# A change to a kernel

A Trainium2 kernel in Tile for eight cores. Each change is traced through the code before it is run; then its result is given, and at the end why.

## The inputs

From the reference program:

~~~python
kernel_name = 'mk_seq_postln_d1_jaxref_r8_7c2ab9'
~~~

The reference program's inputs, by name, type and shape, before any split over the cores:

~~~text
L0_attn_x: bfloat16 [8, 256, 256]
L0_attn_Wq: bfloat16 [256, 256]
L0_attn_Wk: bfloat16 [64, 256]
L0_attn_Wv: bfloat16 [64, 256]
L0_attn_Wo: bfloat16 [256, 256]
L0_ffn_gate_w: bfloat16 [32, 256]
L0_ffn_w11: bfloat16 [32, 128, 256]
L0_ffn_w33: bfloat16 [32, 128, 256]
L0_ffn_w22: bfloat16 [32, 256, 128]
L0_ffn_sw1: bfloat16 [256, 256]
L0_ffn_sw2: bfloat16 [256, 256]
L0_ffn_sw3: bfloat16 [256, 256]
~~~

## The kernel

This version passes the check below. Lines that stand in the diff are not repeated here, as marked.

~~~python
import math
import ml_dtypes
import numpy as np
import concourse.bass as bass
import concourse.tile as tile
from concourse import mybir
ALL = ("core_a", "core_b", "hbm")
# ... lines 8 to 21 stand in the diff
        "L0_ffn_w11": (ALL, None, None),
# ... lines 23 to 66 stand in the diff
        omine = [cst.tile([128, 256], BF16, name=f"omine{c}") for c in range(2)]
# ... lines 68 to 137 stand in the diff
                    T.transpose(t[:, o:o + 128], w[:, 2 * p + el, dc * 128:(dc + 1) * 128], idb)
# ... lines 139 to 304 stand in the diff
        V.max(out=m8[:], in_=gm[:])
        pen = wk.tile([128, 8], F32, name="pen")
        V.tensor_scalar(out=pen[:], in0=gm[:], scalar1=m8[:, 3:4], scalar2=-1e30, op0=ALU.is_lt, op1=ALU.mult)
        ml = wk.tile([128, 32], F32, name="ml")
        V.tensor_tensor(out=ml[:].rearrange("p (g e) -> p g e", g=8), in0=lg[:].rearrange("p (g e) -> p g e", g=8),
# ... lines 310 to 390 stand in the diff
~~~

## The check

Each version is built for the chip and then run in the instruction-level simulator with its race detector on. The run must end, and the outputs must be finite and agree with the reference within bounds. A version can fail by a data race, a semaphore race, a deadlock, NaN or inf, wrong values, a read of memory that it has not written, or a refusal by the build. The simulator fills memory that was never written with NaN and refuses most reads of bytes that still belong to an earlier tile. Tile gives a tile its slot at its first write; tiles of one tag take their slots in the order in which the code first writes them, while other ready work may be reordered; a deadlock over slots is found when the kernel is built. The race detector takes semaphore waits and drains, with what follows from them, as order. Queue order serves between TensorE's matmuls and transposes, except in the row-tile case below; on another engine it does not order a compute instruction's write after an earlier compute instruction's read, whatever the distance. It also counts as data races, when nothing orders them, two engines on one PSUM bank and 32-partition quadrant, reads included; two matmuls from different row tiles of one tiling mode into one bank and quadrant; and two Pool instructions in which different Q7 cores both read or both write the same 16 partitions, the cores being counted from each operand's start partition. A wait on an engine's compute instruction covers its earlier compute instructions. Most reads of SBUF or PSUM bytes last written under another tensor's name are refused, padding included.

## Change 1, to the kernel above

~~~diff
--- before.py
+++ after.py
@@ -8,14 +8,15 @@
 F32 = mybir.dt.float32
 BF16 = mybir.dt.bfloat16
 F16 = mybir.dt.float16
+U16 = mybir.dt.uint16
 ACT = mybir.ActivationFunctionType
 ALU = mybir.AluOpType
 AX = mybir.AxisListType
 PSUM = bass.MemoryType.PSUM
 H, G, D, S = 16, 4, 16, 256
-NLO = 8
-NEG = -30000.0
+NEG = -1e30
 GROUPS = [list(range(8))]
+NPB = ml_dtypes.bfloat16
 def input_shard_spec():
     return {
         "L0_attn_x": (ALL, None, None),
@@ -23,44 +24,49 @@
         "L0_ffn_w33": (ALL, None, None),
         "L0_ffn_w22": (ALL, None, None),
     }
+def expert_of(m):
+    n, q = m // 4, m % 4
+    p, r = n // 4, n % 4
+    return (2 * r + q // 2) * 4 + 2 * p + q % 2
 def _tables():
-    slopes = (2.0 ** (-8.0 / H)) ** np.arange(1, H + 1)
     p = np.arange(128)[:, None]
     j = np.arange(128)[None, :]
     off = np.sqrt(128.0 + p - j)
-    diag = np.sqrt(np.maximum(p - j, 0))
-    bias = np.zeros((128, H, 256), np.float64)
-    for h in range(H):
-        bias[:, h, :128] = -slopes[h] * off
-        bias[:, h, 128:] = np.where(j <= p, -slopes[h] * diag, NEG)
-    hi = bias.astype(np.float16)
-    lo = (bias - hi.astype(np.float64))[:, :NLO].astype(np.float16)
+    diag = np.where(j <= p, np.sqrt(np.maximum(p - j, 0)), 0)
+    dist = np.concatenate([off, diag], axis=1)
+    hi = np.zeros((128, 4, 256), NPB)
+    lo = np.zeros((128, 4, 256), NPB)
+    for k in range(4):
+        b = -(2.0 ** (-(k + 1) / 2)) * dist
+        hi[:, k] = b.astype(NPB)
+        lo[:, k] = (b - hi[:, k].astype(np.float64)).astype(NPB)
+        hi[:, k, 128:] = np.where(j <= p, hi[:, k, 128:].astype(np.float64), NEG).astype(NPB)
+    tab = np.stack([hi, lo], axis=1).reshape(128, -1).view(np.uint16)
     eye = np.eye(128)
-    idents = np.concatenate(
-        [eye.astype(ml_dtypes.bfloat16).view(np.uint16), eye.astype(np.float16).view(np.uint16)], axis=1
-    )
-    row = np.arange(128) % 64
-    qm = -(row >= 32).astype(np.float32)
-    km = -((row // 16) % 2).astype(np.float32)
-    masks = np.stack([qm, km], axis=1).astype(np.float32)
-    sel = np.zeros((32, 32, 128), np.float32)
-    for e in range(32):
-        sel[e, e] = 1.0
-    return hi, lo, idents, masks, sel.astype(ml_dtypes.bfloat16)
+    qm = -(np.arange(128) % 32 >= 16).astype(np.float32)
+    ids = np.concatenate(
+        [eye.astype(NPB).view(np.uint16), eye.astype(np.float16).view(np.uint16),
+         np.stack([qm, qm], axis=1).astype(np.float32).view(np.uint16)], axis=1)
+    sel = np.zeros((128, 8, 128), np.float32)
+    for rnd in range(2):
+        for k in range(4):
+            for q in range(4):
+                sel[32 * k + expert_of(16 * rnd + 4 * k + q), 4 * rnd + q] = 1.0
+    return tab, ids, sel.astype(NPB).reshape(128, -1)
 def kernel(tc, ins, outs):
     nc = tc.nc
-    out = outs[0]
-    hi, lo, idents, masks, sel = _tables()
-    c_bias = nc.inline_tensor(hi.reshape(128, -1), name="c_bias")
-    c_lo = nc.inline_tensor(lo.reshape(128, -1), name="c_lo")
-    c_id = nc.inline_tensor(idents, name="c_id")
-    c_mask = nc.inline_tensor(masks, name="c_mask")
-    c_sel = nc.inline_tensor(sel.reshape(32, -1), name="c_sel")
+    tab, ids, sel = _tables()
+    consts = dict(
+        tab=nc.inline_tensor(tab, name="c_tab"),
+        ids=nc.inline_tensor(np.ascontiguousarray(ids), name="c_ids"),
+        sel=nc.inline_tensor(sel, name="c_sel"),
+    )
     with (
         tc.tile_pool(name="cst", bufs=1) as cst,
         tc.tile_pool(name="wk", bufs=2) as wk,
-        tc.tile_pool(name="big", bufs=3, space=PSUM) as big,
-        tc.tile_pool(name="yp", bufs=1, space=PSUM) as yp,
+        tc.tile_pool(name="psa", bufs=3, space=PSUM) as psa,
+        tc.tile_pool(name="pss", bufs=1, space=PSUM) as pss,
+        tc.tile_pool(name="psy", bufs=1, space=PSUM) as psy,
     ):
         mine = [cst.tile([128, 1536], BF16, name=f"mine{p}") for p in range(2)]
         every = [cst.tile([128, 8, 1536], BF16, name=f"every{p}") for p in range(2)]
@@ -68,70 +74,122 @@
         oall = [cst.tile([128, 8, 256], BF16, name=f"oall{c}") for c in range(2)]
         with tc.collective(
             replica_groups=GROUPS, shared_outs=[t[:] for t in every + oall], sems=4
-        ) as cc:
-            _body(tc, nc, ins, out, cst, wk, big, yp, cc, mine, every, omine, oall,
-                  c_bias, c_lo, c_id, c_mask, c_sel)
-def _body(tc, nc, ins, out, cst, wk, big, yp, cc, mine, every, omine, oall,
-          c_bias, c_lo, c_id, c_mask, c_sel):
-    V, A, P, T = nc.vector, nc.scalar, nc.gpsimd, nc.tensor
-    def load(shape, dt, name, src, eng):
-        t = cst.tile(shape, dt, name=name)
-        eng.dma_start(out=t[:], in_=src)
-        return t
-    rows = lambda a: a.rearrange("(c p) d -> p c d", p=128)
-    xs = load([128, 2, 256], BF16, "xs", rows(ins["L0_attn_x"][0, :, :]), nc.sync)
-    ids = load([128, 256], mybir.dt.uint16, "ids", c_id[:, :], nc.scalar)
-    wq = load([128, 2, 256], BF16, "wq", rows(ins["L0_attn_Wq"][:, :]), nc.sync)
-    wkv = cst.tile([128, 256], BF16, name="wkv")
-    nc.scalar.dma_start(out=wkv[0:64, :], in_=ins["L0_attn_Wk"][:, :])
-    nc.sync.dma_start(out=wkv[64:128, :], in_=ins["L0_attn_Wv"][:, :])
-    msk = load([128, 2], F32, "msk", c_mask[:, :], nc.scalar)
-    w11 = load([128, 4, 256], BF16, "w11", ins["L0_ffn_w11"].rearrange("e i d -> i e d"), nc.sync)
-    w33 = load([128, 4, 256], BF16, "w33", ins["L0_ffn_w33"].rearrange("e i d -> i e d"), nc.gpsimd)
-    w22 = load([128, 4, 2, 128], BF16, "w22", ins["L0_ffn_w22"].rearrange("e (c p) i -> p e c i", p=128), nc.sync)
-    bias = load([128, H, 256], F16, "bias", c_bias[:, :].rearrange("p (h k) -> p h k", h=H), nc.scalar)
-    blo = load([128, NLO, 256], F16, "blo", c_lo[:, :].rearrange("p (h k) -> p h k", h=NLO), nc.gpsimd)
-    wo = load([128, 2, 256], BF16, "wo", rows(ins["L0_attn_Wo"][:, :]), nc.sync)
-    gw = load([32, 256], BF16, "gw", ins["L0_ffn_gate_w"][:, :], nc.gpsimd)
-    sw1 = load([128, 2, 256], BF16, "sw1", rows(ins["L0_ffn_sw1"][:, :]), nc.sync)
-    sw3 = load([128, 2, 256], BF16, "sw3", rows(ins["L0_ffn_sw3"][:, :]), nc.gpsimd)
-    sw2 = load([128, 2, 256], BF16, "sw2", rows(ins["L0_ffn_sw2"][:, :]), nc.sync)
-    sl = load([32, 32, 128], BF16, "sl", c_sel[:, :].rearrange("p (e k) -> p e k", e=32), nc.gpsimd)
-    idb = ids[:, 0:128].bitcast(BF16)
-    idh = ids[:, 128:256].bitcast(F16)
-    nhalf = cst.tile([128, 1], F32, name="nhalf")
-    P.memset(nhalf[:], -0.5)
-    def ps(shape, dt):
-        return big.tile(shape, dt, name="ps", tag="ps")
-    xT = cst.tile([128, 2, 256], BF16, name="xT")
-    t = ps([128, 2, 256], BF16)
-    for dc in range(2):
+        ) as cc, tc.manual_schedule():
+            Body(tc, nc, ins, outs[0], cst, wk, psa, pss, psy, cc, mine, every, omine, oall, consts).run()
+class Body:
+    def __init__(self, tc, nc, ins, out, cst, wk, psa, pss, psy, cc, mine, every, omine, oall, consts):
+        self.__dict__.update(locals())
+    def a(self, shape, dt):
+        return self.psa.tile(shape, dt, name="pa", tag="pa")
+    def s(self, shape, dt):
+        return self.pss.tile(shape, dt, name="pb", tag="pb")
+    def y(self, shape, dt):
+        return self.psy.tile(shape, dt, name="py", tag="py")
+    def loads(self):
+        nc, cst, ins, consts = self.nc, self.cst, self.ins, self.consts
+        def load(shape, dt, name, src, eng):
+            t = cst.tile(shape, dt, name=name)
+            eng.dma_start(out=t[:], in_=src)
+            return t
+        rows = lambda a: a.rearrange("(c p) d -> p c d", p=128)
+        self.xs = load([128, 2, 256], BF16, "xs", rows(ins["L0_attn_x"][0, :, :]), nc.sync)
+        ids = load([128, 260], U16, "ids", consts["ids"][:, :], nc.scalar)
+        self.wq = load([128, 2, 256], BF16, "wq", rows(ins["L0_attn_Wq"][:, :]), nc.sync)
+        self.wkv = cst.tile([128, 256], BF16, name="wkv")
+        nc.scalar.dma_start(out=self.wkv[0:64, :], in_=ins["L0_attn_Wk"][:, :])
+        nc.sync.dma_start(out=self.wkv[64:128, :], in_=ins["L0_attn_Wv"][:, :])
+        self.tab = load([128, 2, 4, 256], BF16, "tab", consts["tab"].bitcast(BF16)[:, :].rearrange("p (l j k) -> p l j k", l=2, j=4), nc.scalar)
+        self.w33 = load([128, 4, 256], BF16, "w33", ins["L0_ffn_w33"].rearrange("e i d -> i e d"), nc.gpsimd)
+        self.w11 = load([128, 4, 256], BF16, "w11", ins["L0_ffn_w11"].rearrange("e i d -> i e d"), nc.sync)
+        self.w22 = load([128, 4, 2, 128], BF16, "w22", ins["L0_ffn_w22"].rearrange("e (c p) i -> p e c i", p=128), nc.scalar)
+        self.wo = load([128, 2, 256], BF16, "wo", rows(ins["L0_attn_Wo"][:, :]), nc.gpsimd)
+        self.sw1 = load([128, 2, 256], BF16, "sw1", rows(ins["L0_ffn_sw1"][:, :]), nc.gpsimd)
+        self.sw3 = load([128, 2, 256], BF16, "sw3", rows(ins["L0_ffn_sw3"][:, :]), nc.gpsimd)
+        self.sw2 = load([128, 2, 256], BF16, "sw2", rows(ins["L0_ffn_sw2"][:, :]), nc.gpsimd)
+        self.gw = load([32, 256], BF16, "gw", ins["L0_ffn_gate_w"][:, :], nc.gpsimd)
+        self.sel = load([128, 8, 128], BF16, "sel", consts["sel"][:, :].rearrange("p (e k) -> p e k", e=8), nc.gpsimd)
+        self.idb = ids[:, 0:128].bitcast(BF16)
+        self.idh = ids[:, 128:256].bitcast(F16)
+        self.qm = ids[:, 256:258].bitcast(F32)
+    def consts_and_warmup(self):
+        nc, cst = self.nc, self.cst
+        nc.scalar.preload_act_table(ACT.Exp)
+        z = cst.tile([128, 512], BF16, name="zero")
+        nc.vector.memset(z[:], 0.0)
+        t = self.y([128, 512], F32)
+        for _ in range(6):
+            nc.tensor.matmul(t[:], z[:, 0:128], z[:], start=True, stop=True)
+        self.nhalf = cst.tile([128, 1], F32, name="nhalf")
+        nc.gpsimd.memset(self.nhalf[:], -0.5)
+        self.idg = [self.idb]
+        for g in range(1, 4):
+            t = cst.tile([128, 128], BF16, name=f"idg{g}")
+            nc.gpsimd.tensor_scalar(out=t[:], in0=self.idb, scalar1=float(4.0 ** -g), scalar2=None, op0=ALU.mult)
+            self.idg.append(t[:])
+    def prep(self):
+        nc, cst = self.nc, self.cst
+        T, V, A = nc.tensor, nc.vector, nc.scalar
+        idb = self.idb
+        self.xT = cst.tile([128, 2, 256], BF16, name="xT")
+        t = self.s([128, 2, 256], BF16)
+        for dc in range(2):
+            for c in range(2):
+                T.transpose(t[:, dc, c * 128:(c + 1) * 128], self.xs[:, c, dc * 128:(dc + 1) * 128], idb)
+        V.tensor_copy(self.xT[:], t[:])
+        self.wkx = cst.tile([128, 2, 4, 8, 16], BF16, name="wkx")
+        self.wvT = cst.tile([128, 2, 64], BF16, name="wvT")
+        t = self.a([128, 2, 128], BF16)
+        for dc in range(2):
+            T.transpose(t[:, dc, :], self.wkv[:, dc * 128:(dc + 1) * 128], idb)
+        tq = self.a([128, 2, 256], BF16)
+        for dc in range(2):
+            for c in range(2):
+                T.transpose(tq[:, dc, c * 128:(c + 1) * 128], self.wq[:, c, dc * 128:(dc + 1) * 128], idb)
+        for dc in range(2):
+            V.tensor_copy(self.wkx[:, dc], t[:, dc, 0:64].rearrange("p (g x) -> p g x", g=4).unsqueeze(2).to_broadcast([128, 4, 8, 16]))
+        self.wqx = cst.tile([128, 2, 16, 2, 16], BF16, name="wqx")
+        src = tq[:].rearrange("p dc (h x) -> p dc h x", h=16)
+        A.mul(self.wqx[:, :, :, 0, :], src, 0.25)
+        V.tensor_scalar(out=self.wqx[:, :, :, 1, :], in0=src, scalar1=0.25, scalar2=None, op0=ALU.mult)
+        A.copy(self.wvT[:], t[:, :, 64:128])
+        self.qA = [cst.tile([128, 4, 128], BF16, name=f"qA{c}") for c in range(2)]
+        self.kH = cst.tile([128, 4, 256], BF16, name="kH")
+        self.kL = cst.tile([128, 4, 256], BF16, name="kL")
+        self.va = cst.tile([128, 2, 4, 33], BF16, name="va")
+        V.memset(self.va[:, :, :, 16:17], 1.0)
+    def project(self, c):
+        nc, xT = self.nc, self.xT
+        T, V, A = nc.tensor, nc.vector, nc.scalar
+        cs = slice(c * 128, (c + 1) * 128)
+        t = self.a([128, 2, 4, 128], F32)
+        for g in range(4):
+            for dc in range(2):
+                T.matmul(t[:, 0, g, :], self.wkx[:, dc, g].rearrange("p r x -> p (r x)"), xT[:, dc, cs], start=dc == 0, stop=dc == 1)
+        for g in range(4):
+            for dc in range(2):
+                T.matmul(t[:, 1, g, :], self.wqx[:, dc, 4 * g:4 * g + 4].rearrange("p h c x -> p (h c x)"), xT[:, dc, cs], start=dc == 0, stop=dc == 1)
+        yield
+        A.copy(self.kH[:, :, cs], t[:, 0])
+        V.tensor_sub(self.kL[:, :, cs], t[:, 0], self.kH[:, :, cs])
+        yield
+        hiq = self.wk.tile([128, 4, 128], BF16, name="hiq")
+        A.copy(hiq[:], t[:, 1])
+        V.scalar_tensor_tensor(out=self.qA[c][:], in0=hiq[:], scalar=self.qm, in1=t[:, 1], op0=ALU.mult, op1=ALU.add)
+        yield
+    def values(self):
+        nc = self.nc
+        t = self.s([128, 2, 64], F32)
         for c in range(2):
-            T.transpose(t[:, dc, c * 128:(c + 1) * 128], xs[:, c, dc * 128:(dc + 1) * 128], idb)
-    V.tensor_copy(xT[:], t[:])
-    wqT = cst.tile([128, 2, 256], BF16, name="wqT")
-    wkvT = cst.tile([128, 2, 128], BF16, name="wkvT")
-    t = ps([128, 2, 256], BF16)
-    for dc in range(2):
-        for c in range(2):
-            T.transpose(t[:, dc, c * 128:(c + 1) * 128], wq[:, c, dc * 128:(dc + 1) * 128], idb)
-    A.mul(wqT[:], t[:], 0.25)
-    t = ps([128, 2, 128], BF16)
-    for dc in range(2):
-        T.transpose(t[:, dc, :], wkv[:, dc * 128:(dc + 1) * 128], idb)
-    V.tensor_copy(wkvT[:], t[:])
-    wqx = cst.tile([128, 2, 8, 2, 4, 16], BF16, name="wqx")
-    wkx = cst.tile([128, 2, 4, 2, 4, 16], BF16, name="wkx")
-    for dc in range(2):
-        for c in range(4):
-            src = wqT[:, dc, :].rearrange("p (j h x) -> p (j h) x", j=8, h=2).unsqueeze(2).to_broadcast([128, 16, 4, 16])
-            dst = wqx[:, dc].rearrange("p j h c x -> p (j h) c x")
-        V.tensor_copy(dst, src)
-        srck = wkvT[:, dc, 0:64].rearrange("p (g x) -> p g x", g=4).unsqueeze(2).to_broadcast([128, 4, 8, 16])
-        V.tensor_copy(wkx[:, dc].rearrange("p g h c x -> p g (h c) x"), srck)
-    def shard_piece(p):
-        t = ps([128, 1536], BF16)
-        for i, w in enumerate((w11, w33)):
+            for dc in range(2):
+                nc.tensor.matmul(t[:, c, :], self.xT[:, dc, c * 128:(c + 1) * 128], self.wvT[:, dc, :], start=dc == 0, stop=dc == 1)
+        v = t[:].rearrange("p c (g x) -> p c g x", g=4)
+        nc.vector.tensor_copy(self.va[:, :, :, 0:16], v)
+        nc.vector.tensor_sub(self.va[:, :, :, 17:33], v, self.va[:, :, :, 0:16])
+    def shard_piece(self, p):
+        nc, idb = self.nc, self.idb
+        T = nc.tensor
+        t = self.a([128, 1536], BF16)
+        for i, w in enumerate((self.w11, self.w33)):
             for el in range(2):
                 for dc in range(2):
                     o = i * 512 + el * 256 + dc * 128
@@ -139,166 +197,134 @@
         for el in range(2):
             for c in range(2):
                 o = 1024 + el * 256 + c * 128
-                T.transpose(t[:, o:o + 128], w22[:, 2 * p + el, c, :], idb)
-        V.tensor_copy(mine[p][:, 0:768], t[:, 0:768])
-        A.copy(mine[p][:, 768:1536], t[:, 768:1536])
-        return cc.remote_dma_broadcast_einops(
-            every[p][:], mine[p][:], remote_sem=cc.sems[p], repeat="R p c -> S p R c")
-    incs = []
-    qT = [None, None]
-    kT = [None, None]
-    va = [None, None]
-    def project(c):
-        ts_ = slice(c * 128, (c + 1) * 128)
-        qT[c] = cst.tile([128, 8, 128], BF16, name=f"qT{c}")
-        kT[c] = cst.tile([128, 4, 128], BF16, name=f"kT{c}")
-        va[c] = cst.tile([128, 4, 33], BF16, name=f"va{c}")
-        t = ps([128, 8, 128], F32)
-        for j in range(8):
-            for dc in range(2):
-                T.matmul(t[:, j, :], wqx[:, dc, j].rearrange("p h c x -> p (h c x)"), xT[:, dc, ts_], start=dc == 0, stop=dc == 1)
-        hiq = wk.tile([128, 8, 128], BF16, name="hiq")
-        A.copy(hiq[:], t[:])
-        V.scalar_tensor_tensor(out=qT[c][:], in0=hiq[:], scalar=msk[:, 0:1], in1=t[:], op0=ALU.mult, op1=ALU.add)
-        t = ps([128, 6, 128], F32)
-        for g in range(4):
-            for dc in range(2):
-                T.matmul(t[:, g, :], wkx[:, dc, g].rearrange("p h c x -> p (h c x)"), xT[:, dc, ts_], start=dc == 0, stop=dc == 1)
-        hik = wk.tile([128, 4, 128], BF16, name="hik")
-        A.copy(hik[:], t[:, 0:4, :])
-        V.scalar_tensor_tensor(out=kT[c][:], in0=hik[:], scalar=msk[:, 1:2], in1=t[:, 0:4, :], op0=ALU.mult, op1=ALU.add)
-        for dc in range(2):
-            T.matmul(t[:, 4, 0:64], xT[:, dc, ts_], wkvT[:, dc, 64:128], start=dc == 0, stop=dc == 1)
-        vp = t[:, 4, 0:64].rearrange("p (g x) -> p g x", g=4)
-        V.memset(va[c][:, :, 32:33], 1.0)
-        V.tensor_copy(va[c][:, :, 0:16], vp)
-        V.tensor_sub(va[c][:, :, 16:32], vp, va[c][:, :, 0:16])
-    project(0)
-    incs.append(shard_piece(0))
-    project(1)
-    incs.append(shard_piece(1))
-    pT = [None, None]
-    def scores(c):
+                T.transpose(t[:, o:o + 128], self.w22[:, 2 * p + el, c, :], idb)
+        yield
+        m = self.mine[p]
+        nc.vector.tensor_copy(m[:, 0:1024], t[:, 0:1024])
+        nc.scalar.copy(m[:, 1024:1536], t[:, 1024:1536])
+        self.incs.append(self.cc.remote_dma_broadcast_einops(
+            self.every[p][:], m[:], remote_sem=self.cc.sems[p], repeat="R p c -> S p R c"))
+        yield
+    def scores(self, c, sset):
+        T = self.nc.tensor
+        n = 4 if c == 0 else 2
+        w = 128 * (c + 1)
+        ks = slice(128, 256) if c == 0 else slice(0, 256)
+        kk = slice(0, 128) if c == 0 else slice(0, 256)
+        tiles = [self.a([128, 2, n, w], F32) for _ in range(2)]
+        bank = lambda j: tiles[j // 2][:, j % 2]
+        for i in range(n):
+            g = sset * n + i
+            for l in range(2 if g < 3 else 1):
+                for j in range(4):
+                    T.matmul(bank(j)[:, i, :], self.idg[g], self.tab[:, l, j, ks], start=(i == 0 and l == 0), stop=False)
+        for i in range(n):
+            g = sset * n + i
+            for l, k in enumerate((self.kH, self.kL)):
+                for j in range(4):
+                    r = slice(32 * j, 32 * j + 32)
+                    T.matmul(bank(j)[:, i, :], self.qA[c][r, g, :], k[r, g, kk], start=False, stop=(i == n - 1 and l == 1))
+        return bank
+    def softmax(self, c, sset, bank, evac_act):
+        nc = self.nc
+        T, V, A = nc.tensor, nc.vector, nc.scalar
+        n = 4 if c == 0 else 2
         nk = c + 1
-        nb = 8 // nk
-        pt = [cst.tile([128, H, 128], F16, name=f"pT{c}_{k}") for k in range(nk)]
-        nmax = cst.tile([128, H], F32, name=f"nmax{c}")
-        for b in range(H // nb):
-            s = ps([128, 2, nb // 2, nk * 128], F32)
-            ksl = slice(128, 256) if c == 0 else slice(0, 256)
-            for par in range(2):
-                hsl = slice(b * nb + par, (b + 1) * nb, 2)
-                low = b * nb < NLO
-                T.matmul(s[:, par], idh, bias[:, hsl, ksl], start=True, stop=False)
-                if low:
-                    T.matmul(s[:, par], idh, blo[:, hsl, ksl], start=False, stop=False)
-            for i in range(nb // 2):
-                for par in range(2):
-                    h = b * nb + 2 * i + par
-                    r = slice(64 * par, 64 * par + 64)
-                    for k in range(nk):
-                        T.matmul(s[:, par, i, k * 128:(k + 1) * 128], qT[c][r, h // 2, :], kT[k][r, h // 4, :],
-                                 start=False, stop=(i == nb // 2 - 1 and k == nk - 1))
-            nm = nmax[:, b * nb:(b + 1) * nb]
-            V.tensor_reduce(out=nm.rearrange("p (a i) -> p a i", a=2), in_=s[:], axis=AX.X, op=ALU.max, negate=True)
-            pr = wk.tile([128, nb, nk * 128], F16, name="pr", tag="pr")
-            for i in range(nb // 2):
-                for par in range(2):
-                    A.activation(out=pr[:, 2 * i + par, :], in_=s[:, par, i, :], func=ACT.Exp,
-                                 bias=nm[:, par * (nb // 2) + i:par * (nb // 2) + i + 1], scale=1.0)
-            tp = ps([128, nk, nb, 128], F16)
-            for i in range(nb):
-                for k in range(nk):
-                    T.transpose(tp[:, k, i, :], pr[:, i, k * 128:(k + 1) * 128], idh)
+        late = None
+        for j in range(4):
+            nm = self.wk.tile([128, n], F32, name="nm", bufs=4)
+            V.tensor_reduce(out=nm[:], in_=bank(j), axis=AX.X, op=ALU.max, negate=True)
+            yield
+            pr = self.wk.tile([128, n, nk, 128], F16, name="pr", bufs=3)
+            for i in range(n):
+                A.activation(out=pr[:, i].rearrange("p k q -> p (k q)"), in_=bank(j)[:, i, :], func=ACT.Exp, bias=nm[:, i:i + 1], scale=1.0)
+            if late is not None:
+                self.p_out(c, sset, *late, evac_act)
+            late = (j, pr)
+            yield
+        self.p_out(c, sset, *late, evac_act)
+        yield
+    def p_out(self, c, sset, j, pr, evac_act):
+        n, nk = (4, 1) if c == 0 else (2, 2)
+        tp = self.y([128, n, nk, 128], F16)
+        for i in range(n):
             for k in range(nk):
-                V.tensor_copy(pt[k][:, b * nb:(b + 1) * nb, :], tp[:, k])
-        pT[c] = pt
-    x1f = [None, None]
-    x1T = [None, None]
-    cb = [None, None]
-    woT = cst.tile([128, 2, 256], BF16, name="woT")
-    t = ps([128, 2, 256], BF16)
-    for kc in range(2):
-        for dc in range(2):
-            T.transpose(t[:, kc, dc * 128:(dc + 1) * 128], wo[:, dc, kc * 128:(kc + 1) * 128], idb)
-    A.copy(woT[:], t[:])
-    s1T = cst.tile([128, 2, 2, 256], BF16, name="s1T")
-    s2T = cst.tile([128, 2, 256], BF16, name="s2T")
-    gwT = cst.tile([128, 2, 32], BF16, name="gwT")
-    def prep_shared():
-        t = ps([128, 7, 256], BF16)
-        for w, sw in enumerate((sw1, sw3)):
-            for dc in range(2):
-                for ic in range(2):
-                    T.transpose(t[:, 2 * w + dc, ic * 128:(ic + 1) * 128], sw[:, ic, dc * 128:(dc + 1) * 128], idb)
-        for ic in range(2):
-            for dc in range(2):
-                T.transpose(t[:, 4 + ic, dc * 128:(dc + 1) * 128], sw2[:, dc, ic * 128:(ic + 1) * 128], idb)
-        for dc in range(2):
-            T.transpose(t[:, 6, dc * 32:(dc + 1) * 32], gw[:, dc * 128:(dc + 1) * 128], idb[0:32, 0:32])
-        A.copy(s1T[:].rearrange("p w c i -> p (w c) i"), t[:, 0:4, :])
-        V.tensor_copy(s2T[:], t[:, 4:6, :])
-        V.tensor_copy(gwT[:], t[:, 6, 0:64].rearrange("p (c e) -> p c e", c=2))
-    def rstd_of(mv):
-        ve = wk.tile([128, 1], F32, name="ve")
-        V.tensor_scalar(out=ve[:], in0=mv[:, 1:2], scalar1=1e-5, scalar2=None, op0=ALU.add)
-        rs = wk.tile([128, 1], F32, name="rs")
-        P.tensor_tensor(out=rs[:], in0=ve[:], in1=nhalf[:], op=ALU.pow)
+                self.nc.tensor.transpose(tp[:, i, k, :], pr[:, i, k, :], self.idh)
+        dst = self.pT[c][:, j, n * sset:n * sset + n]
+        if evac_act:
+            self.nc.scalar.copy(dst, tp[:])
+        else:
+            self.nc.vector.tensor_copy(dst, tp[:])
+    def rstd_of(self, mv):
+        ve = self.wk.tile([128, 1], F32, name="ve")
+        self.nc.vector.tensor_scalar(out=ve[:], in0=mv[:, 1:2], scalar1=1e-5, scalar2=None, op0=ALU.add)
+        rs = self.wk.tile([128, 1], F32, name="rs")
+        self.nc.gpsimd.tensor_tensor(out=rs[:], in0=ve[:], in1=self.nhalf[:], op=ALU.pow)
         return rs
-    def finish_attn(c):
-        o = ps([128, 2, 8, 64], F32)
+    def chain(self, c):
+        nc, wk, cst, idb = self.nc, self.wk, self.cst, self.idb
+        T, V, A = nc.tensor, nc.vector, nc.scalar
+        o = self.s([128, H, 17], F32)
         for h in range(H):
             for k in range(c + 1):
-                T.matmul(o[:, h // 8, h % 8, 0:33], pT[c][k][:, h, :], va[k][:, h // 4, :], start=k == 0, stop=k == c)
-        ov = o[:].rearrange("p a b x -> p (a b) x")
+                pt = self.pT[c][:, h % 4, h // 4, k, :]
+                T.matmul(o[:, h, :], pt, self.va[:, k, h // 4, 0:17], start=(h == 0 and k == 0), stop=False)
+                T.matmul(o[:, h, 0:16], pt, self.va[:, k, h // 4, 17:33], start=False, stop=(h == H - 1 and k == c))
+        yield
         rs = wk.tile([128, H], F32, name="rsum")
-        V.reciprocal(rs[:], ov[:, :, 32])
-        oc = wk.tile([128, H, 16], F32, name="oc")
-        V.tensor_reduce(out=oc[:], in_=ov[:, :, 0:32].rearrange("p h (l x) -> p h x l", l=2), axis=AX.X, op=ALU.add)
+        V.reciprocal(rs[:], o[:, :, 16])
         on = wk.tile([128, H, 16], F32, name="on")
-        V.tensor_mul(on[:], oc[:], rs[:].unsqueeze(2).to_broadcast([128, H, 16]))
+        V.tensor_mul(on[:], o[:, :, 0:16], rs[:].unsqueeze(2).to_broadcast([128, H, 16]))
         oh = wk.tile([128, 2, 256], BF16, name="oh")
         onf = on[:].rearrange("p h x -> p (h x)")
         V.tensor_copy(oh[:, 0, :], onf)
         V.tensor_sub(oh[:, 1, :], onf, oh[:, 0, :])
-        t = ps([128, 4, 128], BF16)
+        yield
+        t = self.s([128, 4, 128], BF16)
         for hl in range(2):
             for kc in range(2):
                 T.transpose(t[:, 2 * hl + kc, :], oh[:, hl, kc * 128:(kc + 1) * 128], idb)
+        yield
         oT = wk.tile([128, 4, 128], BF16, name="oT")
         V.tensor_copy(oT[:], t[:])
-        hp = ps([128, 256], F32)
-        T.matmul(hp[:], idb, xs[:, c, :], start=True, stop=False)
-        for hl in range(2):
-            for kc in range(2):
-                T.matmul(hp[:], oT[:, 2 * hl + kc, :], woT[:, kc, :], start=False, stop=(hl == 1 and kc == 1))
+        yield
+        hp = self.s([128, 256], F32)
+        T.matmul(hp[:], idb, self.xs[:, c, :], start=True, stop=False)
+        for q in range(4):
+            T.matmul(hp[:], oT[:, q, :], self.woT[:, q % 2, :], start=False, stop=q == 3)
+        yield
         st = wk.tile([128, 6], F32, name="st")
         V.bn_stats(out=st[:], in_=hp[:])
         mv = wk.tile([128, 2], F32, name="mv")
         V.bn_aggr(out=mv[:], in_=st[:])
-        rstd = rstd_of(mv)
-        xf = cst.tile([128, 256], F32, name=f"x1f{c}")
+        rstd = self.rstd_of(mv)
+        yield
+        xh = cst.tile([128, 2, 256], BF16, name=f"x1h{c}")
+        V.tensor_scalar(out=xh[:, 0, :], in0=hp[:], scalar1=mv[:, 0:1], scalar2=rstd[:], op0=ALU.subtract, op1=ALU.mult)
+        xf = wk.tile([128, 256], F32, name="x1f")
         V.tensor_scalar(out=xf[:], in0=hp[:], scalar1=mv[:, 0:1], scalar2=rstd[:], op0=ALU.subtract, op1=ALU.mult)
-        xh = cst.tile([128, 2, 256], BF16, name=f"x1h{c}")
-        A.copy(xh[:, 0, :], xf[:])
+        x1T = self.x1T[c]
+        t = self.s([128, 4, 128], BF16)
+        for dc in range(2):
+            T.transpose(t[:, dc, :], xh[:, 0, dc * 128:(dc + 1) * 128], idb)
+        yield
+        V.tensor_copy(x1T[:, 0:2, :], t[:, 0:2, :])
         V.tensor_sub(xh[:, 1, :], xf[:], xh[:, 0, :])
-        t = ps([128, 4, 128], BF16)
-        for hl in range(2):
-            for dc in range(2):
-                T.transpose(t[:, 2 * hl + dc, :], xh[:, hl, dc * 128:(dc + 1) * 128], idb)
-        x1T[c] = cst.tile([128, 4, 128], BF16, name=f"x1T{c}")
-        V.tensor_copy(x1T[c][:], t[:])
-        x1f[c] = xh
-    def gate(c):
-        lp = ps([128, 32], F32)
+        self.x1h[c] = xh
+        yield "x1"
+        for dc in range(2):
+            T.transpose(t[:, 2 + dc, :], xh[:, 1, dc * 128:(dc + 1) * 128], idb)
+        yield
+        V.tensor_copy(x1T[:, 2:4, :], t[:, 2:4, :])
+        yield
+        lp = self.s([128, 32], F32)
         for q in range(4):
-            T.matmul(lp[:], x1T[c][:, q, :], gwT[:, q % 2, :], start=q == 0, stop=q == 3)
+            T.matmul(lp[:], x1T[:, q, :], self.gwT[:, q % 2, :], start=q == 0, stop=q == 3)
+        yield
+        th = wk.tile([128, 32], F32, name="th")
+        A.activation(out=th[:], in_=lp[:], func=ACT.Tanh, scale=0.5)
         lg = wk.tile([128, 32], F32, name="lg")
         V.tensor_copy(lg[:], lp[:])
-        th = wk.tile([128, 32], F32, name="th")
-        A.activation(out=th[:], in_=lp[:], func=ACT.Tanh, scale=0.5)
-        sg = wk.tile([128, 32], F32, name="sgm")
-        V.tensor_scalar(out=sg[:], in0=th[:], scalar1=0.5, scalar2=0.5, op0=ALU.mult, op1=ALU.add)
         gm = wk.tile([128, 8], F32, name="gm")
         V.tensor_reduce(out=gm[:], in_=lg[:].rearrange("p (g e) -> p g e", g=8), axis=AX.X, op=ALU.max)
         m8 = wk.tile([128, 8], F32, name="m8")
@@ -310,81 +336,212 @@
                         in1=pen[:].unsqueeze(2).to_broadcast([128, 8, 4]), op=ALU.add)
         n8 = wk.tile([128, 8], F32, name="n8")
         V.max(out=n8[:], in_=ml[:])
+        sg = wk.tile([128, 32], F32, name="sgm")
+        V.tensor_scalar(out=sg[:], in0=th[:], scalar1=0.5, scalar2=0.5, op0=ALU.mult, op1=ALU.add)
         w = wk.tile([128, 32], F32, name="w")
         ws = wk.tile([128, 1], F32, name="ws")
         V.scalar_tensor_tensor(out=w[:], in0=ml[:], scalar=n8[:, 5:6], in1=sg[:], op0=ALU.is_ge, op1=ALU.mult, accum_out=ws[:])
         wr = wk.tile([128, 1], F32, name="wr")
         V.reciprocal(wr[:], ws[:])
-        cf = wk.tile([128, 32], BF16, name="cf")
-        V.tensor_scalar(out=cf[:], in0=w[:], scalar1=wr[:], scalar2=2.5, op0=ALU.mult, op1=ALU.mult)
-        t = ps([32, 128], BF16)
-        T.transpose(t[:], cf[:], idb)
-        cT = wk.tile([32, 128], BF16, name="cT")
+        cf = wk.tile([128, 4, 32], BF16, name="cf")
+        V.tensor_scalar(out=cf[:], in0=w[:].unsqueeze(1).to_broadcast([128, 4, 32]), scalar1=wr[:], scalar2=2.5, op0=ALU.mult, op1=ALU.mult)
+        yield
+        t = self.s([128, 128], BF16)
+        T.transpose(t[:], cf[:].rearrange("p r e -> p (r e)"), idb)
+        yield
+        cT = wk.tile([128, 128], BF16, name="cT")
         V.tensor_copy(cT[:], t[:])
-        cb[c] = cst.tile([128, 32, 128], BF16, name=f"cb{c}")
-        for b in range(4):
-            t = ps([128, 8, 128], F32)
-            for e in range(8):
-                T.matmul(t[:, e, :], sl[:, 8 * b + e, :], cT[:], start=True, stop=True)
-            A.copy(cb[c][:, 8 * b:8 * b + 8, :], t[:])
-    def moe(c, pieces):
-        xT1 = x1T[c]
-        y = yp.tile([128, 256], F32, name="y", tag="y")
-        T.matmul(y[:], idb, x1f[c][:, 0, :], start=True, stop=False)
-        T.matmul(y[:], idb, x1f[c][:, 1, :], start=False, stop=False)
-        def up(gu, i, w1, w3):
+        self.cT[c] = cT
+        yield "c"
+    def spread(self, c, rnd):
+        T, A = self.nc.tensor, self.nc.scalar
+        tiles = [self.a([128, 2, 4, 128], F32) for _ in range(2)]
+        for q in range(4):
+            for k in range(4):
+                r = slice(32 * k, 32 * k + 32)
+                T.matmul(tiles[k // 2][:, k % 2, q, :], self.sel[r, 4 * rnd + q, :], self.cT[c][r, :], start=q == 0, stop=q == 3)
+        for i in range(2):
+            A.copy(self.cb[c][:, 4 * rnd + 2 * i:4 * rnd + 2 * i + 2], tiles[i][:])
+    def prep_shared(self):
+        nc, idb = self.nc, self.idb
+        T = nc.tensor
+        t = self.a([128, 7, 256], BF16)
+        for w, sw in enumerate((self.sw1, self.sw3)):
             for dc in range(2):
-                T.matmul(gu[:, 0, i, :], w1[dc], xT1[:, dc, :], start=dc == 0, stop=dc == 1)
+                for ic in range(2):
+                    T.transpose(t[:, 2 * w + dc, ic * 128:(ic + 1) * 128], sw[:, ic, dc * 128:(dc + 1) * 128], idb)
+        for ic in range(2):
             for dc in range(2):
-                T.matmul(gu[:, 1, i, :], w3[dc], xT1[:, dc, :], start=dc == 0, stop=dc == 1)
-        def act(gu, n, cbv):
-            sgt = wk.tile([128, 4, 128], BF16, name="sgt", bufs=3)
-            A.activation(out=sgt[:, 0:n, :], in_=gu[:, 0, 0:n, :], func=ACT.Silu)
-            h2 = wk.tile([128, 4, 128], BF16, name="h2", bufs=3)
-            V.tensor_mul(h2[:, 0:n, :], sgt[:, 0:n, :], gu[:, 1, 0:n, :])
-            if cbv is None:
-                return h2
-            h3 = wk.tile([128, 4, 128], BF16, name="h3", bufs=3)
-            V.tensor_mul(h3[:].rearrange("p (r e) t -> p r e t", r=2), h2[:].rearrange("p (r e) t -> p r e t", r=2), cbv)
-            return h3
-        gu = ps([128, 2, 4, 128], F32)
-        for ic in range(2):
-            up(gu, ic, [s1T[:, 0, dc, ic * 128:(ic + 1) * 128] for dc in range(2)],
-               [s1T[:, 1, dc, ic * 128:(ic + 1) * 128] for dc in range(2)])
-        h2 = act(gu, 2, None)
-        for ic in range(2):
-            T.matmul(y[:], h2[:, ic, :], s2T[:, ic, :], start=False, stop=False)
-        for p in pieces:
-            ev = every[p]
-            for r in range(4):
-                gu = ps([128, 2, 4, 128], F32)
-                for q in range(4):
-                    rk, el = 2 * r + q // 2, q % 2
-                    up(gu, q, [ev[:, rk, el * 256 + dc * 128:el * 256 + dc * 128 + 128] for dc in range(2)],
-                       [ev[:, rk, 512 + el * 256 + dc * 128:512 + el * 256 + dc * 128 + 128] for dc in range(2)])
-                cbv = cb[c][:, 8 * r:8 * r + 8, :].rearrange("p (r e) t -> p r e t", r=2)[:, :, 2 * p:2 * p + 2, :]
-                h3 = act(gu, 4, cbv)
-                for q in range(4):
-                    rk, el = 2 * r + q // 2, q % 2
-                    T.matmul(y[:], h3[:, q, :], ev[:, rk, 1024 + el * 256:1024 + el * 256 + 256],
-                             start=False, stop=(p == pieces[-1] and r == 3 and q == 3))
-        st = wk.tile([128, 6], F32, name="st")
+                T.transpose(t[:, 4 + ic, dc * 128:(dc + 1) * 128], self.sw2[:, dc, ic * 128:(ic + 1) * 128], idb)
+        for dc in range(2):
+            T.transpose(t[:, 6, dc * 32:(dc + 1) * 32], self.gw[:, dc * 128:(dc + 1) * 128], idb[0:32, 0:32])
+        yield
+        nc.vector.tensor_copy(self.s1T[:].rearrange("p w c i -> p (w c) i"), t[:, 0:4, :])
+        nc.scalar.copy(self.s2T[:], t[:, 4:6, :])
+        nc.scalar.copy(self.gwT[:], t[:, 6, 0:64].rearrange("p (c e) -> p c e", c=2))
+        yield
+    def prep_wo(self):
+        t = self.a([128, 2, 256], BF16)
+        for kc in range(2):
+            for dc in range(2):
+                self.nc.tensor.transpose(t[:, kc, dc * 128:(dc + 1) * 128], self.wo[:, dc, kc * 128:(kc + 1) * 128], self.idb)
+        self.nc.scalar.copy(self.woT[:], t[:])
+    def up(self, c, n):
+        nc, wk = self.nc, self.wk
+        T, V, A = nc.tensor, nc.vector, nc.scalar
+        xT1 = self.x1T[c]
+        gu = self.a([128, 2, 4, 128], F32)
+        ne = 2 if n < 0 else 4
+        for w in range(2):
+            for q in range(ne):
+                for dc in range(2):
+                    if n < 0:
+                        wt = self.s1T[:, w, dc, q * 128:(q + 1) * 128]
+                    else:
+                        p, r = n // 4, n % 4
+                        o = w * 512 + (q % 2) * 256 + dc * 128
+                        wt = self.every[p][:, 2 * r + q // 2, o:o + 128]
+                    T.matmul(gu[:, w, q, :], wt, xT1[:, dc, :], start=dc == 0, stop=dc == 1)
+        sgt = wk.tile([128, 4, 128], BF16, name="sgt", bufs=3)
+        A.activation(out=sgt[:, 0:ne, :], in_=gu[:, 0, 0:ne, :], func=ACT.Silu)
+        h2 = wk.tile([128, 4, 128], BF16, name="h2", bufs=6)
+        V.tensor_mul(h2[:, 0:ne, :], sgt[:, 0:ne, :], gu[:, 1, 0:ne, :])
+        return h2
+    def scale(self, c, n, h2):
+        h3 = self.wk.tile([128, 4, 128], BF16, name="h3", bufs=3)
+        self.nc.vector.tensor_mul(h3[:], h2[:], self.cb[c][:, n])
+        return h3
+    def down(self, y, n, h):
+        T = self.nc.tensor
+        if n < 0:
+            for ic in range(2):
+                T.matmul(y[:], h[:, ic, :], self.s2T[:, ic, :], start=False, stop=False)
+            return
+        p, r = n // 4, n % 4
+        for q in range(4):
+            o = 1024 + (q % 2) * 256
+            T.matmul(y[:], h[:, q, :], self.every[p][:, 2 * r + q // 2, o:o + 256], start=False, stop=(n == 7 and q == 3))
+    def residual(self, c):
+        y = self.y([128, 256], F32)
+        self.nc.tensor.matmul(y[:], self.idb, self.x1h[c][:, 0, :], start=True, stop=False)
+        self.nc.tensor.matmul(y[:], self.idb, self.x1h[c][:, 1, :], start=False, stop=False)
+        return y
+    def finish(self, c, y):
+        nc, wk, cc = self.nc, self.wk, self.cc
+        V = nc.vector
+        st = wk.tile([128, 6], F32, name="st2")
         V.bn_stats(out=st[:], in_=y[:])
-        mv = wk.tile([128, 2], F32, name="mv")
+        mv = wk.tile([128, 2], F32, name="mv2")
         V.bn_aggr(out=mv[:], in_=st[:])
-        rstd = rstd_of(mv)
-        V.tensor_scalar(out=omine[c][:], in0=y[:], scalar1=mv[:, 0:1], scalar2=rstd[:], op0=ALU.subtract, op1=ALU.mult)
-        inc = cc.remote_dma_broadcast_einops(oall[c][:], omine[c][:], remote_sem=cc.sems[2 + c], repeat="R p c -> S p R c")
-        cc.wait_inc(cc.sems[2 + c], inc, acquire=[oall[c][:]])
-        nc.sync.dma_start(out=out[:, c * 128:(c + 1) * 128, :].rearrange("r p d -> p r d"), in_=oall[c][:])
-    scores(0)
-    finish_attn(0)
-    prep_shared()
-    gate(0)
-    scores(1)
-    finish_attn(1)
-    gate(1)
-    for p in range(2):
-        cc.wait_inc(cc.sems[p], incs[p], acquire=[every[p][:]])
-    moe(0, (0, 1))
-    moe(1, (0, 1))
+        rstd = self.rstd_of(mv)
+        V.tensor_scalar(out=self.omine[c][:], in0=y[:], scalar1=mv[:, 0:1], scalar2=rstd[:], op0=ALU.subtract, op1=ALU.mult)
+        oall = self.oall[c]
+        inc = cc.remote_dma_broadcast_einops(oall[:], self.omine[c][:], remote_sem=cc.sems[2 + c], repeat="R p c -> S p R c")
+        cc.wait_inc(cc.sems[2 + c], inc, acquire=[oall[:]])
+        nc.sync.dma_start(out=self.out[:, c * 128:(c + 1) * 128, :].rearrange("r p d -> p r d"), in_=oall[:])
+    def run(self):
+        nc, cst = self.nc, self.cst
+        self.incs = []
+        self.x1h, self.cT = [None, None], [None, None]
+        self.pT = [cst.tile([128, 4, 4, c + 1, 128], F16, name=f"pT{c}") for c in range(2)]
+        self.x1T = [cst.tile([128, 4, 128], BF16, name=f"x1T{c}") for c in range(2)]
+        self.cb = [cst.tile([128, 8, 4, 128], BF16, name=f"cb{c}") for c in range(2)]
+        self.woT = cst.tile([128, 2, 256], BF16, name="woT")
+        self.s1T = cst.tile([128, 2, 2, 256], BF16, name="s1T")
+        self.s2T = cst.tile([128, 2, 256], BF16, name="s2T")
+        self.gwT = cst.tile([128, 2, 32], BF16, name="gwT")
+        end = object()
+        def step(g, n=1):
+            for _ in range(n):
+                if next(g, end) is end:
+                    return False
+            return True
+        def drain(g):
+            while step(g):
+                pass
+        self.loads()
+        self.consts_and_warmup()
+        self.prep()
+        drain(self.project(0))
+        bank = self.scores(0, 0)
+        sm = self.softmax(0, 0, bank, False)
+        step(sm)
+        p1 = self.project(1)
+        step(p1)
+        step(sm)
+        step(p1)
+        step(sm)
+        step(p1, 2)
+        self.values()
+        sp0 = self.shard_piece(0)
+        step(sp0)
+        step(sm)
+        step(sp0, 2)
+        step(sm, 2)
+        sp1 = self.shard_piece(1)
+        step(sp1)
+        step(sm, 2)
+        step(sp1, 2)
+        drain(sm)
+        for p in range(2):
+            self.cc.wait_inc(self.cc.sems[p], self.incs[p], acquire=[self.every[p][:]])
+        self.prep_wo()
+        ch = self.chain(0)
+        step(ch)
+        bank = self.scores(1, 0)
+        sm = self.softmax(1, 0, bank, True)
+        alive = True
+        while step(ch) and step(sm):
+            pass
+        drain(sm)
+        ps = self.prep_shared()
+        step(ps)
+        step(ch)
+        step(ps)
+        bank = self.scores(1, 1)
+        sm = self.softmax(1, 1, bank, True)
+        while step(sm):
+            step(ch)
+        nc.scalar.preload_act_table(ACT.Silu)
+        h = {-1: self.up(0, -1)}
+        step(ch, 2)
+        y = self.residual(0)
+        h[0] = self.up(0, 0)
+        step(ch, 2)
+        h[1] = self.up(0, 1)
+        drain(ch)
+        h[2] = self.up(0, 2)
+        self.spread(0, 0)
+        self.down(y, -1, h[-1])
+        self.spread(0, 1)
+        ch = self.chain(1)
+        k = 0
+        seq = [(0, n) for n in range(3, 8)] + [(1, n) for n in range(-1, 8)]
+        pend = [(0, n) for n in range(3)]
+        hs = {(0, n): h[n] for n in range(3)}
+        ys = {0: y}
+        h3 = {}
+        done_chain = False
+        def retire():
+            c, n = pend.pop(0)
+            hh = hs.pop((c, n))
+            if n >= 0:
+                hh = self.scale(c, n, hh)
+            if n == -1:
+                ys[c] = self.residual(c)
+            self.down(ys[c], n, hh)
+            if n == 7:
+                self.finish(c, ys[c])
+        for c, n in seq:
+            if c == 1 and n == -1:
+                drain(ch)
+            hs[(c, n)] = self.up(c, n)
+            if c == 1 and n == 0:
+                self.spread(1, 0)
+                self.spread(1, 1)
+            pend.append((c, n))
+            if len(pend) > 2:
+                retire()
+            step(ch, 3)
+        while pend:
+            retire()
~~~

### Trace

1. Hunks in the diff's order.
 - Constants: `NLO` goes, `NEG` becomes -1e30, and U16 and NPB are added.
 - `_tables`: three arrays, `tab` [128, 2048] as uint16, `ids` [128, 260], `sel` [128, 1024].
 - `kernel`: PSUM pools `psa` (3 slots), `pss` (1), `psy` (1), and `tc.manual_schedule()`.
 - `Body`: `loads`, `consts_and_warmup`, `prep`, `project`, `values`, `shard_piece`.
 - `scores`, `softmax`, `p_out`: four 32-row tiles, one bank per j.
 - `chain`: attention output, first norm and gate, as a generator on the tag `pb`. `spread`, `prep_shared`, `prep_wo`, `up`, `scale`, `down`, `residual`, `finish` follow.
 - `run`: interleaves the generators with `step` and `drain`, and places the two `wait_inc` calls on `every` earlier.

2. Tables. Head h = 4g+j has slope 2^(-(h+1)/2) = 2^(-(j+1)/2) · 4^-g. `tab` holds the j factor and `float(4.0 ** -g)` in `idg` holds the g factor, so they agree. The mask is put into `hi` after `lo` is formed, and `diag` is 0 above the diagonal, so `lo` is 0 there. `ids` is 128+128+4 = 260 columns, which matches the load, and `ids[:, 256:258].bitcast(F32)` gives one float per partition. This closes.

3. PSUM space. The largest `pa` tile, [128,2,4,128] F32, is 4096 bytes, two banks, so three slots take 6 banks. `pb` holds at most [128,16,17] F32 = 1088 bytes, one bank. `py` holds [128,512] F32 = 2048 bytes, one bank. The total is 8 banks, and the Trainium skill's PSUM page gives 8. It fits exactly.

4. Row tiles. Do two row tiles meet in one bank? In `scores`, `bank = lambda j: tiles[j // 2][:, j % 2]` gives every j 2048 bytes, its own bank, and `r = slice(32 * j, 32 * j + 32)` uses that j only. In `spread`, `tiles[k // 2][:, k % 2, q, :]` does the same for k. The full-row bias matmuls come first in the same bank and are of another tiling mode. No conflict is seen.

5. Accumulation flags. In `scores`, `start=(i == 0 and l == 0)` clears each bank once. Later i find clear bits and overwrite, then add, which is the first idiom of the PSUM page. In `chain`, `start=(h == 0 and k == 0)` clears the bank of `o` once; each later h overwrites 17 columns and then adds on 16. `va` has 0:16 high, 16 the ones, 17:33 low, all written by `prep` and `values` before `chain(0)`. This closes.

6. Slots of `pa` in code order. `scores(0, 0)` holds two, and `project(1)` takes the third. It ends with `step(p1, 2)` before `sp0` takes a slot. `sp0` ends with `step(sp0, 2)` before `sp1`, by which time the first score tile has also finished at j=1. `prep_wo` follows `drain(sm)`. The most live is 3. The later `up` and `spread` tiles are consumed where they are made. No slot cycle.

7. Slots of `py` and `pb`. `residual(0)` comes after the last `p_out`, and `residual(1)` after `finish(0)`, so `py` has one live tile. Within `chain`, each `pb` tile has its last read before the next is written (`hp` ends at `xf`, then `t`). `chain(1)` starts after `drain(ch)`. This closes.

8. Names read by the generators: who writes `woT`, `gwT`, `s1T`, `s2T` before their first read? `run` creates them without writing. `woT` is written by `prep_wo()` before `ch = self.chain(0)`. `gwT` is written only by `nc.scalar.copy(self.gwT[:], t[:, 6, 0:64]...)` in `prep_shared`, after its first yield, so that generator must have taken its second step. `gwT` is read in `chain` by `T.matmul(lp[:], x1T[:, q, :], self.gwT[:, q % 2, :], ...)`. Does that read come after?

9. Yields of `chain`, counted: 1 after the `o` matmuls, 2 after `oh`, 3 after the transposes of `oh`, 4 after `oT`, 5 after `hp`, 6 after `rstd`, 7 after the first transposes of `xh`, 8 is `"x1"`, 9 after the second transposes, 10 after `x1T[:, 2:4, :]`, 11 after the `lp` matmuls, 12 after `cf`, 13 after the transpose, 14 is `"c"`.

10. Yields of `softmax`: two for each of four j makes 8, and one after the last `p_out` makes 9. The tenth `next` meets the end and `step` gives False.

11. The loop `while step(ch) and step(sm): pass`. Before it, `step(ch)` has taken `chain` to yield 1. Trip 1 takes `chain` to 2 and `softmax` to 1. Trip 5 takes them to 6 and 5. Trip 9 takes them to 10 and 9, both True. Trip 10 evaluates `step(ch)` first, so `chain` runs from yield 10 to yield 11 and issues the four `lp` matmuls. Only then does `step(sm)` give False and end the loop.

12. The next lines are `drain(sm)`, `ps = self.prep_shared()`, `step(ps)`, `step(ch)`, `step(ps)`. The second `step(ps)` holds the copy into `gwT`. So the matmuls reading `gwT` stand in the code before its only writer. Could scheduling repair it? Dependencies follow the traced order, in which the copy is a write after that read, so no edge can make the read wait for it. The read meets bytes that nothing has written under that name; the tile has not even had a first write to give it a slot. The generators' order is fixed in Python, so this holds on every schedule.

13. Remaining places. `s1T` and `s2T` are read in `up(0, -1)` and `down`, after `step(ps)` has run twice. For `chain(1)`, `gwT` is already written. `cT[0]` is set before `spread(0, 0)`. `every` is acquired before its first read in `up(0, 0)`. These close.

14. Weighing. Tables, banks, row tiles and slots close. One fault is certain: trip 10 of the `chain`/`softmax` loop issues the gate matmuls before `prep_shared` writes `gwT`. The forecast is a refused read of never-written memory. A build that expresses the slotless tile as a deadlock, or NaN out of those bytes, would be the less direct form of the same fault.

Verdict before the run: it reads memory that it has not written, or goes out of bounds (chance of passing: 4 in 100).

### Result

The version read memory that it had not written, or went out of bounds.

~~~text
concourse.bass_interp.WorkerFailure: Worker process crashed during simulation: 3 (exit code 1), 4 (exit code 1), 7 (exit code 1), 8 (exit code 1)
Worker 3 raised RuntimeError: Attempt to read data for sbuf tensor gwT_131 (id: 23) accessed memory that's uninitialized
(The other workers' errors are in this exception's `raised`, and on stderr.)
~~~

## Trying a fix

Steps 11 and 12 of the trace found this fault. The message's tensor `gwT_131` is the `gwT` of those steps, named by worker 3; the other workers' errors are not printed. A repair has to complete `prep_shared` before `chain(0)` can reach its `lp` matmuls.

~~~diff
--- before.py
+++ after.py
@@ -487,4 +487,5 @@
             self.cc.wait_inc(self.cc.sems[p], self.incs[p], acquire=[self.every[p][:]])
         self.prep_wo()
+        drain(self.prep_shared())
         ch = self.chain(0)
         step(ch)
@@ -495,8 +496,5 @@
             pass
         drain(sm)
-        ps = self.prep_shared()
-        step(ps)
         step(ch)
-        step(ps)
         bank = self.scores(1, 1)
         sm = self.softmax(1, 1, bank, True)
~~~

All copies of `prep_shared` now stand before `chain(0)` is created, so `gwT`, `s1T` and `s2T` have their writer ahead of every read. Its `pa` tile is consumed before `scores(1, 0)` takes two slots, so at most three stay live and the eight banks still suffice. The chain keeps its step count. The remaining risk is a fault in the later expert or final-norm code that the early stop hid; the recount of slots, flags and expert order shows none. Chance of passing: 80 in 100.

The patched version passed the check.

The pass confirms that the `gwT` copy now precedes the `lp` matmuls and that no later fault stopped the check; the patched version was not run on a chip. The patch cures the fault. It gives up the split of `prep_shared` around `step(ch)`, so its transposes and copies now stand ahead of `chain(0)` in the code. Alternatively, the loop could end with the chain at yield 10, with both `step(ps)` before the lone `step(ch)`. That alternative was not run, and neither hunk was tested alone.

## Why change 1 failed

The rule comes from the check's text: most reads, this one included, must find memory that has been written. A writer traced after its reader gives that read nothing to wait for.

The version before the change called `prep_shared()` whole before `gate(0)`, so the order of the calls protected the read. The generators left it to the count of steps.

On a chip the matmul would take whatever SBUF holds, as no wait can follow from a later write. Wrong gate values for the first chunk are likely; not run.

The trace in hindsight. Steps 9 to 12 decided it: the yields of `chain` (14) and `softmax` (9), then trip 10, recount to the same numbers. The arithmetic of steps 2 and 3 (260 columns, 6 + 1 + 1 banks) also recounts. The patched version's pass settles the remaining doubts of steps 4 to 7 for the check only. Step 14's alternatives, a deadlock or NaN, are settled: the simulator refused the read. Step 12's remark on the slot is not shown by the message, and the finding does not need it.

To carry over. When straight-line phases become generators advanced by `step`, count the yields of each to find which step traces the first read of a tile and which traces its only writer, including the extra step that `A and B` takes in A when B ends the loop.
